# A change to a kernel

A Trainium2 kernel in Tile for eight cores. Each change is traced through the code before it is run; then its result is given, and at the end why.

## The inputs

From the reference program:

~~~python
kernel_name = 'mk_adj_preln_d4_adj_r2_f86ce2'
~~~

The reference program's inputs, by name, type and shape, before any split over the cores:

~~~text
x: bfloat16 [64, 128, 256]
adj: bfloat16 [64, 128, 128]
nodemask: bfloat16 [64, 128]
L0_gnn_Wqk: bfloat16 [256, 512]
L0_gnn_Wv: bfloat16 [256, 256]
L1_gnn_Wq_w: bfloat16 [256, 256]
L1_gnn_Wq_b: bfloat16 [256]
L1_gnn_Wk_w: bfloat16 [256, 256]
L1_gnn_Wk_b: bfloat16 [256]
L1_gnn_Wv_w: bfloat16 [256, 256]
L1_gnn_Wv_b: bfloat16 [256]
L2_gnn_w: bfloat16 [256, 256]
L2_gnn_a: bfloat16 [256]
L3_gnn_W1: bfloat16 [512, 256]
L3_gnn_b1: bfloat16 [512]
L3_gnn_gamma: bfloat16 [512]
L3_gnn_beta: bfloat16 [512]
L3_gnn_W2: bfloat16 [256, 512]
L3_gnn_b2: bfloat16 [256]
~~~

## The kernel

This version passes the check below. Parts that the changes do not touch are left out, as marked.

~~~python
import concourse.bass as bass
from concourse import mybir
from concourse.libnrt import CoreAddress, get_dma_mask_from_physical, logical_to_physical_core_id
ALL8 = ("core_a", "core_b", "hbm")
BF16 = mybir.dt.bfloat16
F32 = mybir.dt.float32
A = mybir.AluOpType
AF = mybir.ActivationFunctionType
EPS = 1e-5
G = 2
NG = 8 // G
D = 256
W = G * 128
SKEW = 4000
def input_shard_spec():
    return {"x": (ALL8, None, None), "adj": (ALL8, None, None), "nodemask": (ALL8, None)}
def flat(t):
    return t[:].rearrange("p a b -> p (a b)")
class Bank:
    def __init__(self, shape, dt):
        self.shape, self.dt = shape, dt
        self.left, self.end, self.slot, self.tile = 0, 0.0, None, None
    def __getitem__(self, idx):
        return self.tile[idx]
class Op:
    def __init__(self, idx, alts, group):
        self.idx, self.alts, self.group = idx, alts, group
        self.preds, self.succs, self.banks = set(), [], []
        self.prio = self.ready = 0.0
        self.eng = self.start = self.end = None
class Plan:
    TAIL = {"T": 200.0, "V": 170.0, "S": 190.0, "P": 130.0}
    SAME = {"T": 0.0, "V": 130.0, "S": 150.0, "P": 60.0}
    def __init__(self):
        self.ops, self.writer, self.readers, self.arrive, self.group = [], {}, {}, {}, 0
    def load(self, key, t):
        self.arrive[key] = t
    def add(self, alts, r=(), w=()):
        op = Op(len(self.ops), alts, self.group)
        for k in r:
            b = k[0] if isinstance(k, tuple) else k
            if k in self.writer:
                op.preds.add(self.writer[k])
            elif k in self.arrive:
                op.ready = max(op.ready, self.arrive[k])
            else:
                raise KeyError(k)
            if isinstance(b, Bank) and b not in op.banks:
                op.banks.append(b)
        for k in w:
            b = k[0] if isinstance(k, tuple) else k
            if isinstance(b, Bank) and b not in op.banks:
                op.banks.append(b)
            if k in self.writer:
                op.preds.add(self.writer[k])
            self.writer[k] = op
        op.preds.discard(op)
        for b in op.banks:
            b.left += 1
        for p in op.preds:
            p.succs.append(op)
        self.ops.append(op)
        return op
    @staticmethod
    def cost(eng, c, t):
        return c * (0.84 if t < 12000 else 0.53) if eng == "T" else c
    def order(self, skew):
        for op in reversed(self.ops):
            c = min(self.cost(e, a[0], 1e9) + self.TAIL[e] for e, a in op.alts.items())
            op.prio = c + max((s.prio for s in op.succs), default=0.0)
        free = {"T": 1000.0, "V": 500.0, "S": 1800.0, "P": 1400.0}
        slots = [0.0] * 8
        held = [False] * 8
        waiting = {op: len(op.preds) for op in self.ops}
        avail = [op for op in self.ops if not op.preds]
        done = []
        def ready_on(op, e):
            t = op.ready
            for p in op.preds:
                t = max(t, p.end + (self.SAME[e] if p.eng == e else self.TAIL[p.eng]))
            return t
        while avail:
            best = {}
            nslot = min((slots[k] for k in range(8) if not held[k]), default=None)
            for op in avail:
                new = [b for b in op.banks if b.slot is None]
                if new and nslot is None:
                    continue
                pick = None
                for e, a in op.alts.items():
                    t = max(free[e], ready_on(op, e), (nslot + 150.0) if new else 0.0)
                    f = t + self.cost(e, a[0], t) * LOAD[e] + self.TAIL[e]
                    if pick is None or f < pick[0]:
                        pick = (f, t, e)
                f, t, e = pick
                rank = op.prio - skew * op.group
                best.setdefault(e, []).append((t, -rank, op.idx, op))
            choice = None
            for e, cands in best.items():
                t0 = min(c[0] for c in cands)
                c = min((c for c in cands if c[0] <= t0 + LOOK), key=lambda c: (c[1], c[2]))
                if choice is None or c[0] < choice[0]:
                    choice = (c[0], e, c[3])
            assert choice is not None, "no PSUM bank can be freed"
            t, e, op = choice
            for b in op.banks:
                if b.slot is None:
                    k = min((k for k in range(8) if not held[k]), key=lambda k: slots[k])
                    b.slot, held[k] = k, True
            op.eng, op.start = e, t
            op.end = free[e] = t + self.cost(e, op.alts[e][0], t)
            for b in op.banks:
                b.left -= 1
                b.end = max(b.end, op.end + self.TAIL[e])
                if b.left == 0:
                    held[b.slot], slots[b.slot] = False, b.end
            avail.remove(op)
            done.append(op)
            for s in op.succs:
                waiting[s] -= 1
                if waiting[s] == 0:
                    avail.append(s)
        assert len(done) == len(self.ops)
        return sorted(done, key=lambda o: (o.start, o.idx))
LOAD = {"T": 1.0, "V": 2.5, "S": 1.8, "P": 1.0}
LOOK = 60.0
def kernel(tc, ins, outs):
    nc = tc.nc
    out = outs[0]
    V, S, P, T = nc.vector, nc.scalar, nc.gpsimd, nc.tensor
    POOL, SP = mybir.EngineType.Pool, mybir.EngineType.SP
    with (
        tc.tile_pool(name="const", bufs=1) as cp,
        tc.tile_pool(name="work", bufs=1) as wp,
        tc.tile_pool(name="psum", bufs=1, space=bass.MemoryType.PSUM) as pp,
    ):
        S.preload_act_table_set("exp_and_others")
        plan = Plan()
        def bank(dt=F32, n=512):
            return Bank([128, n], dt)
        def ctile(shape, name, dt=BF16):
            return cp.tile(shape, dt, name=name)
        def wtile(g, shape, name, dt=BF16):
            return wp.tile(shape, dt, name=f"{name}_{g}")
        def v_ps(n, ptr=0):
            return 65 + 1.042 * n + 60 * ptr
        def v_ps16(n):
            return 65 + 0.521 * n
        def v_fast(n, ptr=0):
            return 67 + 0.27 * n + 60 * ptr
        def v_tt(n):
            return 67 + 0.53 * n
        def a_ps(n, extra=0):
            return 52 + 0.835 * n + 93 * extra
        def a_sb(n, extra=0):
            return 94 + 0.835 * n + 93 * extra
        def p_z(n):
            return 315 + 0.83 * n
        def p_tt(n):
            return 145 + 1.87 * n
        VT = 70
        PT = 148
        xs, adjs = [], []
        for g in range(NG):
            xs.append(wtile(g, [128, G, D], "x0"))
            adjs.append(wtile(g, [128, G, 128], "adj"))
        clock = [1470.0]
        def arrived(key, nbytes):
            clock[0] += max(nbytes / 360.0, 50.0) + 15
            plan.load(key, clock[0] + 920)
        def load_group(g):
            nc.sync.dma_start(xs[g][:], ins["x"][g * G : (g + 1) * G].rearrange("g n d -> n g d"))
            arrived(("x0", g), G * 65536)
            nc.sync.dma_start(adjs[g][:], ins["adj"][g * G : (g + 1) * G].rearrange("g n m -> n g m"))
            arrived(("adj", g), G * 65536)
        def load_w(name, rows, cols):
            t = ctile([128, rows // 128, cols], "w_" + name)
            nc.sync.dma_start(t[:], ins[name][:, :].rearrange("(c p) n -> p c n", p=128))
            arrived(name, rows * cols * 2)
            return t
# ... lines 181 to 183 left out
        def load_row(name, n):
            t = rowbuf[:, used[0] : used[0] + n]
            nc.sync.dma_start(rowbuf[0:1, used[0] : used[0] + n], ins[name][:].rearrange("(o n) -> o n", o=1))
            used[0] += n
            arrived(name, 110000)
            return t
# ... lines 190 to 194 left out
        masks = ctile([G, NG, 128], "masks")
# ... lines 196 to 214 left out
        b2r = load_row("L3_gnn_b2", 256)
        def mm(cols, calls, r, w):
            plan.add({"T": (cols, calls)}, r, w)
        def dve(cost, fn, r, w):
            plan.add({"V": (cost, fn)}, r, w)
        def act(cost, fn, r, w):
            plan.add({"S": (cost, fn)}, r, w)
        def pool(cost, fn, r, w):
            plan.add({"P": (cost, fn)}, r, w)
        def evac(dst, src, n, r, w, relu=False, bf=False):
            if relu:
                fv = lambda: V.tensor_scalar(dst(), src(), 0.0, None, A.max)
            else:
                fv = lambda: V.tensor_copy(dst(), src())
            fs = lambda: S.activation(dst(), src(), AF.Relu if relu else AF.Copy)
            plan.add({"V": (v_ps16(n) if bf else v_ps(n), fv), "S": (a_ps(n), fs)}, r, w)
        def tr(dst, src):
            T.matmul(dst, src, ident[: src.shape[0], : src.shape[0]], is_transpose=True)
        ident = ctile([128, 128], "ident")
        def mk_ident():
            P.memset(ident[:], 1.0)
            P.affine_select(
                out=ident[:], in_=ident[:], compare_op=A.is_equal, fill=0.0, base=0,
                pattern=[[-1, 128]], channel_multiplier=1,
            )
        ones = ctile([128, 256], "ones")
# ... lines 241 to 244 left out
        mhot = ctile([128, NG, G, 128], "mhot")
        pool(800, lambda: P.memset(mhot[:], 0.0), [], ["mhot0"])
        def rep(src, n, rkey, name):
            t = ctile([128, n, 128], name)
            def f(e):
                def go():
                    for k in range(n):
                        e.tensor_copy(t[:, k, :], src[:, k : k + 1].to_broadcast([128, 128]))
                return go
            plan.add({"P": (240 * n, f(P)), "V": (200 * n, f(V))}, [rkey], [name])
            return t
        warm = bank()
        dummy = ctile([128, 512], "dummy")
        pool(300, lambda: P.memset(dummy[:], 0.0), [], ["dummy"])
        def f():
            for _ in range(6):
                T.matmul(warm[:], dummy[:, 0:128], dummy[:], start=True, stop=True)
        mm(6 * 512, f, ["dummy"], [warm])
        def prep_l0():
            wqkT = ctile([128, 4, 256], "wqkT")
            pt = bank(BF16, 1024)
            for h in range(2):
                def f(h=h):
                    for a in (2 * h, 2 * h + 1):
                        for d in range(2):
                            tr(pt[:, a * 256 + d * 128 : a * 256 + (d + 1) * 128], wqk[:, d, a * 128 : (a + 1) * 128])
# ... lines 271 to 274 left out
                )
            m0 = ctile([128, 2, 256], "m0")
            pm = bank()
            def f():
                for d in range(2):
                    for a in range(2):
                        T.matmul(pm[:, d * 256 : (d + 1) * 256], wqkT[:, a, d * 128 : (d + 1) * 128], wqkT[:, 2 + a, :], start=a == 0, stop=a == 1)
            mm(1024, f, [("wqkT", 0), ("wqkT", 1)], [pm])
            evac(lambda: flat(m0), lambda: pm[:], 512, [pm], ["m0"])
            m16 = ctile([G, NG, 128], "m16", F32)
            dve(335, lambda: V.tensor_scalar(m16[:], masks[:], 1.0 / 16.0, None, A.mult), ["masks"], ["m16"])
            pmk = bank(BF16, 1024)
            mm(30, lambda: tr(pmk[:, 0:8], mask8[:]), ["mask8", "ident"], [pmk])
            def f():
                for k in range(G):
                    V.tensor_copy(mhot[:, :, k, k], pmk[:, 0:8].rearrange("p (g k) -> p g k", k=G)[:, :, k])
            dve(140, f, [pmk, "mhot0"], ["mhot"])
            return dict(m0=m0, m16=m16)
        def prep_l1():
            m1 = ctile([128, 2, 256], "m1")
            pm = bank()
            def f():
                for d in range(2):
                    for o in range(2):
                        T.matmul(pm[:, d * 256 : (d + 1) * 256], wq1[:, o, d * 128 : (d + 1) * 128], wk1[:, o, :], start=o == 0, stop=o == 1)
            mm(1024, f, ["L1_gnn_Wq_w", "L1_gnn_Wk_w"], [pm])
            evac(lambda: flat(m1), lambda: pm[:], 512, [pm], ["m1"])
            wv1T = ctile([128, 2, 256], "wv1T")
            pt = bank(BF16, 1024)
            def f():
                for d in range(2):
                    for o in range(2):
                        tr(pt[:, d * 256 + o * 128 : d * 256 + (o + 1) * 128], wv1[:, o, d * 128 : (d + 1) * 128])
            mm(512, f, ["L1_gnn_Wv_w", "ident"], [pt])
            evac(lambda: flat(wv1T), lambda: pt[:, 0:512], 512, [pt], ["wv1T"], bf=True)
            pb = bank()
            def f():
                for o in range(2):
                    T.matmul(pb[:, o : o + 1], bqr[:, o * 128 : (o + 1) * 128], ones[:, 0:1], start=True, stop=True)
                    T.matmul(pb[:, 2 + o : 3 + o], bkr[:, o * 128 : (o + 1) * 128], ones[:, 0:1], start=True, stop=True)
            mm(160, f, ["L1_gnn_Wq_b", "L1_gnn_Wk_b", "ones"], [(pb, "col")])
            bcol = ctile([128, 4], "bcol")
            dve(VT, lambda: V.tensor_copy(bcol[:], pb[:, 0:4]), [(pb, "col")], ["bcol"])
            bqrep = rep(bcol, 2, "bcol", "bqrep")
            def f():
                for o in range(2):
                    T.matmul(pb[:, 256:512], bqrep[:, o, :], wk1[:, o, :], start=o == 0, stop=o == 1)
                for d in range(2):
                    for o in range(2):
                        T.matmul(pb[:, 8 + d : 9 + d], wq1[:, o, d * 128 : (d + 1) * 128], bcol[:, 2 + o : 3 + o], start=o == 0, stop=o == 1)
            mm(700, f, ["bcol", "bqrep", "L1_gnn_Wq_w", "L1_gnn_Wk_w"], [(pb, "cu")])
            def f():
                for o in range(2):
                    T.matmul(pb[:, 10:11], bqrep[:, o, :], bcol[:, 2 + o : 3 + o], start=o == 0, stop=o == 1)
            mm(80, f, ["bcol", "bqrep"], [(pb, "s")])
            crow = ctile([128, 256], "crow")
            dve(331, lambda: V.tensor_scalar(crow[:], pb[:, 256:512], 1.0 / 128.0, None, A.mult), [(pb, "cu")], ["crow"])
            ucol = ctile([128, 3], "ucol", F32)
            dve(VT, lambda: V.tensor_copy(ucol[:], pb[:, 8:11]), [(pb, "cu"), (pb, "s")], ["ucol"])
            pv = bank()
            mm(256, lambda: T.matmul(pv[:, 0:256], ones[:, 0:128], bvr, start=True, stop=True), ["ones", "L1_gnn_Wv_b"], [pv])
            bvb = ctile([128, 256], "bvb")
            evac(lambda: bvb[:], lambda: pv[:, 0:256], 256, [pv], ["bvb"])
            return dict(m1=m1, wv1T=wv1T, bvb=bvb, crow=crow, urep=rep(ucol, 2, "ucol", "urep"), scol=ucol[:, 2:3])
        def prep_l2():
            pa = bank()
            mm(256, lambda: T.matmul(pa[:, 0:256], ones[:, 0:128], ar, start=True, stop=True), ["ones", "L2_gnn_a"], [pa])
            wa = ctile([128, 2], "wa", F32)
            junk = ctile([128, 256], "junk_wa")
            for d in range(2):
                dve(
                    350,
                    lambda d=d: V.tensor_tensor_reduce(junk[:], w2[:, d, :], pa[:, 0:256], 1.0, 0.0, A.mult, A.add, wa[:, d : d + 1]),
                    [pa, "L2_gnn_w"], ["wa"],
                )
            return dict(warep=rep(wa, 2, "wa", "warep"))
        def prep_l3():
# ... lines 352 to 354 left out
                def f(d=d):
                    for h in range(4):
                        tr(pt[:, d * 512 + h * 128 : d * 512 + (h + 1) * 128], w31[:, h, d * 128 : (d + 1) * 128])
                mm(512, f, ["L3_gnn_W1", "ident"], [(pt, d)])
                evac(lambda d=d: w1T[:, d, :], lambda d=d: pt[:, d * 512 : (d + 1) * 512], 512, [(pt, d)], [("w1T", d)], bf=True)
            gsum = ctile([128, 2], "gsum", F32)
            bsum = ctile([128, 2], "bsum", F32)
            wg = ctile([128, 2, 512], "wg")
            wgc = ctile([128, 2, 512], "wgc")
            junk = ctile([128, 512], "junk_wg")
            pga, pbe = bank(), bank()
            mm(512, lambda: T.matmul(pga[:], ones[:, 0:128], gar, start=True, stop=True), ["ones", "L3_gnn_gamma"], [pga])
            mm(512, lambda: T.matmul(pbe[:], ones[:, 0:128], ber, start=True, stop=True), ["ones", "L3_gnn_beta"], [pbe])
            for o in range(2):
                dve(
                    610,
                    lambda o=o: V.tensor_tensor_reduce(wg[:, o, :], w32[:, o, :], pga[:], 1.0, 0.0, A.mult, A.add, gsum[:, o : o + 1]),
                    [pga, "L3_gnn_W2"], [("gsum", o)],
                )
                dve(VT, lambda o=o: V.tensor_scalar(gsum[:, o : o + 1], gsum[:, o : o + 1], 1.0 / 512.0, None, A.mult), [("gsum", o)], [("gmean", o)])
                dve(
                    263, lambda o=o: V.tensor_scalar(wgc[:, o, :], wg[:, o, :], gsum[:, o : o + 1], None, A.subtract),
                    [("gmean", o)], [("wgc", o)],
                )
            w2T = ctile([128, 4, 256], "w2T")
            pt2 = bank(BF16, 1024)
            for k in range(2):
                def f(k=k):
                    for h in (2 * k, 2 * k + 1):
                        for o in range(2):
                            tr(pt2[:, h * 256 + o * 128 : h * 256 + (o + 1) * 128], wgc[:, o, h * 128 : (h + 1) * 128])
                mm(512, f, [("wgc", 0), ("wgc", 1), "ident"], [(pt2, k)])
                evac(
                    lambda k=k: w2T[:, 2 * k : 2 * k + 2, :].rearrange("p a d -> p (a d)"),
# ... lines 389 to 398 left out
            def f():
                for o in range(2):
                    T.matmul(pbt[:, o * 128 : (o + 1) * 128], brep[:, o, :], ident[:], start=True, stop=True)
# ... lines 402 to 404 left out
            return dict(w1T=w1T, w2T=w2T, betaB=betaB)
        def normalize(g, L, x, xk, var, nmean, rk):
            rs = wtile(g, [128, G], f"rstd{L}", F32)
            nm = wtile(g, [128, G], f"nm{L}", F32)
# ... lines 409 to 411 left out
                {"P": (PT, lambda: P.tensor_tensor(nm[:], nmean[:], rs[:], A.mult)),
                 "V": (VT, lambda: V.tensor_tensor(nm[:], nmean[:], rs[:], A.mult))},
                [("rs", L, g)], [("nm", L, g)],
            )
            for i in range(G):
                a = lambda i=i: (z[:, i], x[:, i], rs[:, i : i + 1], nm[:, i : i + 1])
                def fp(a=a):
                    o, x_, r_, n_ = a()
                    P.tensor_scalar(o, x_, r_, n_, A.mult, A.add)
                def fv(a=a):
                    o, x_, r_, n_ = a()
                    V.tensor_scalar(o, x_, r_, n_, A.mult, A.add)
                def fs(a=a):
                    o, x_, r_, n_ = a()
                    S.activation(o, x_, AF.Identity, scale=r_, bias=n_)
                plan.add(
                    {"P": (p_z(D), fp), "V": (v_fast(D, 2), fv), "S": (a_sb(D, 2), fs)},
                    [xk(i), ("rs", L, g), ("nm", L, g)], [("z", L, g, i)],
                )
            return z
        def layernorm_first(g):
            x = xs[g]
            st = wtile(g, [128, G, 6], "bnst", F32)
            mv = wtile(g, [128, G, 2], "mv", F32)
            for i in range(G):
                dve(335, lambda i=i: V.bn_stats(st[:, i], x[:, i]), [("x0", g)], [("st", g, i)])
                dve(75, lambda i=i: V.bn_aggr(mv[:, i], st[:, i]), [("st", g, i)], [("mv", g, i)])
            nmean = wtile(g, [128, G], "nmean0", F32)
            var = wtile(g, [128, G], "var0", F32)
            dve(
                2 * VT,
                lambda: (V.tensor_scalar(var[:], mv[:, :, 1], EPS, None, A.add), V.tensor_scalar(nmean[:], mv[:, :, 0], -1.0, None, A.mult)),
                [("mv", g, i) for i in range(G)], [("var", 0, g)],
            )
            return normalize(g, 0, x, lambda i: ("x0", g), var, nmean, ("var", 0, g))
        def layernorm(g, L, x, s1, s2):
            nmean = wtile(g, [128, G], f"nmean{L}", F32)
            q = wtile(g, [128, G], f"q{L}", F32)
            var = wtile(g, [128, G], f"var{L}", F32)
            ks1 = [("x", L, g, i) for i in range(G)]
            dve(VT, lambda: V.tensor_scalar(nmean[:], s1[:], -1.0 / D, None, A.mult), ks1, [("nmean", L, g)])
            dve(VT, lambda: V.scalar_tensor_tensor(q[:], s1[:], 1.0 / D, nmean[:], A.mult, A.mult), [("nmean", L, g)], [("q", L, g)])
            dve(
                VT, lambda: V.scalar_tensor_tensor(var[:], q[:], EPS, s2[:], A.add, A.add),
                [("q", L, g)] + [("s2", L, g, i) for i in range(G)], [("var", L, g)],
            )
            return normalize(g, L, x, lambda i: ("x", L, g, i), var, nmean, ("var", L, g))
        def residual(g, L, src, scale, x, xk, r):
            xn = wtile(g, [128, G, D], f"x{L}")
            s1 = wtile(g, [128, G], f"s1_{L}", F32)
            s2 = wtile(g, [128, G], f"s2_{L}", F32)
            jk = wtile(g, [128, D], "sqjunk")
# ... lines 464 to 471 left out
                def fs(i=i):
                    S.activation(jk[:], xn[:, i], AF.Square, scale=1.0 / 16.0, accum_out=s2[:, i : i + 1])
                def fv(i=i):
                    V.tensor_tensor_reduce(jk[:], xn[:, i], xn[:, i], 1.0 / 256.0, 0.0, A.mult, A.add, s2[:, i : i + 1])
                plan.add({"S": (a_sb(D, 1), fs), "V": (345, fv)}, [("x", L, g, i)], [("s2", L, g, i)])
            return xn, s1, s2
        def transposed_relu(g, L, z):
            pt = bank(BF16, 1024)
            for i in range(G):
                def f(i=i):
                    for c in range(2):
                        tr(pt[:, c * W + i * 128 : c * W + (i + 1) * 128], z[:, i, c * 128 : (c + 1) * 128])
                mm(256, f, [("z", L, g, i), "ident"], [(pt, i)])
            hT = wtile(g, [128, 2, W], f"hT{L}")
            evac(lambda: flat(hT), lambda: pt[:, 0 : 2 * W], 2 * W, [(pt, i) for i in range(G)], [("hT", L, g)], relu=True, bf=True)
            return hT
# ... lines 488 to 490 left out
                def f(e=e):
                    o = pg[:, e * W : (e + 1) * W]
                    if bias_row is not None:
                        T.matmul(o, bias_row[:, e * 128 : (e + 1) * 128], ones[:, 0:W], start=True, stop=False)
                    for d in range(2):
                        T.matmul(o, m[:, d, e * 128 : (e + 1) * 128], hT[:, d, :], start=bias_row is None and d == 0, stop=d == 1)
# ... lines 497 to 500 left out
        def values(g, L, hT, w, wk, bias_row=None, bk=()):
            pv = bank()
            for i in range(G):
                def f(i=i):
                    o = pv[:, i * D : (i + 1) * D]
                    if bias_row is not None:
                        T.matmul(o, ones[:, 0:128], bias_row, start=True, stop=False)
                    for d in range(2):
                        T.matmul(o, hT[:, d, i * 128 : (i + 1) * 128], w[:, d, :], start=bias_row is None and d == 0, stop=d == 1)
                mm(2 * D + (D if bias_row is not None else 0), f, [("hT", L, g), wk, *bk], [(pv, i)])
            return pv
        def values_sb(g, L, *args):
            pv = values(g, L, *args)
            vs = wtile(g, [128, G, D], f"vs{L}")
            evac(lambda: flat(vs), lambda: pv[:], G * D, [(pv, i) for i in range(G)], [("vs", L, g)])
            return vs
        def graph_structure(g):
            a = adjs[g]
            pt = bank(BF16, 1024)
            def f():
                for i in range(G):
                    tr(pt[:, i * 128 : (i + 1) * 128], a[:, i, :])
            mm(W, f, [("adj", g), "ident"], [pt])
            aT = wtile(g, [128, G, 128], "aT")
            H = wtile(g, [128, G, 128], "H")
            HT = wtile(g, [128, G, 128], "HT")
            evac(lambda: flat(aT), lambda: pt[:, 0:W], W, [pt], [("aT", g)], bf=True)
            dve(135, lambda: V.tensor_scalar(H[:], a[:], 0.0, None, A.not_equal), [("adj", g)], [("H", g)])
            dve(135, lambda: V.tensor_scalar(HT[:], aT[:], 0.0, None, A.not_equal), [("aT", g)], [("HT", g)])
            pd = bank()
            def f():
                for i in range(G):
                    T.matmul(pd[:, i : i + 1], HT[:, i, :], aT[:, i, 0:1], start=True, stop=True)
                    T.matmul(pd[:, G + i : G + i + 1], H[:, i, :], ones[:, 0:1], start=True, stop=True)
                    T.matmul(pd[:, 2 * G + i : 2 * G + i + 1], aT[:, i, :], ones[:, 0:1], start=True, stop=True)
            mm(6 * 50, f, [("H", g), ("HT", g), ("aT", g), "ones"], [(pd, "d")])
            dd = wtile(g, [128, 3 * G], "dd", F32)
            dm = wtile(g, [128, 2 * G], "dm", F32)
            dn = wtile(g, [128, 2 * G], "dn", F32)
            dve(VT, lambda: V.tensor_copy(dd[:], pd[:, 0 : 3 * G]), [(pd, "d")], [("dd", g)])
            dve(VT, lambda: V.tensor_scalar(dm[:], dd[:, 0 : 2 * G], 1.2e-38, None, A.max), [("dd", g)], [("dm", g)])
            dve(94, lambda: V.reciprocal(dm[:], dm[:]), [("dm", g)], [("dr", g)])
            dve(VT, lambda: V.scalar_tensor_tensor(dn[:], dd[:, 0 : 2 * G], 0.0, dm[:], A.is_gt, A.mult), [("dr", g)], [("dn", g)])
            dg = wtile(g, [128, G, 128], "dg")
            BDHT = wtile(g, [128, G, 128], "BDHT")
# ... lines 546 to 548 left out
                    {"P": (340, lambda i=i: P.tensor_scalar(dg[:, i], ident[:], dn[:, i : i + 1], 1.0, A.mult, A.mult)),
                     "V": (163, lambda i=i: V.tensor_scalar(dg[:, i], ident[:], dn[:, i : i + 1], None, A.mult))},
# ... lines 551 to 554 left out
                def fs(c=c):
                    o, s_, p_ = c()
                    S.activation(o, s_, AF.Copy, scale=p_)
                def fv(c=c):
                    o, s_, p_ = c()
                    V.tensor_scalar(o, s_, p_, None, A.mult)
                plan.add({"S": (a_ps(128, 1), fs), "V": (v_ps(128, 1), fv)}, [(p2, i), ("dn", g)], [("BDHT", g, i)])
                mm(128, lambda i=i: T.matmul(p2[:, 256 + i * 128 : 256 + (i + 1) * 128], HT[:, i], BDHT[:, i], start=True, stop=True), [("BDHT", g, i), ("HT", g)], [(p2, "u", i)])
            TT = wtile(g, [128, G, 128], "TT")
            evac(lambda: flat(TT), lambda: p2[:, 256 : 256 + W], W, [(p2, "u", i) for i in range(G)], [("TT", g)])
            return aT, TT, dd[:, 2 * G : 3 * G]
        def layer0(g, z, aT, w):
# ... lines 567 to 569 left out
            for i in range(G):
                def f(i=i):
                    sl = slice(i * 128, (i + 1) * 128)
                    for d in range(2):
                        T.matmul(pS[:, sl], hT[:, d, sl], tT[:, d, sl], start=d == 0, stop=d == 1)
                mm(256, f, [("hT", 0, g), ("gT", 0, g)], [(pS, i)])
            prod = wtile(g, [128, G, 128], "prod")
            dve(335, lambda: V.tensor_tensor(flat(prod), pS[:, 0:W], flat(aT), A.mult), [(pS, 0), (pS, 1), ("aT", g)], [("prod", g)])
            def f():
                for i in range(G):
                    T.matmul(pS[:, 256:384], mhot[:, g, i, :], prod[:, i, :], start=i == 0, stop=i == G - 1)
            mm(256, f, [("prod", g), "mhot"], [(pS, "w")])
            wr = wtile(g, [G, 128], "wr", F32)
            mx = wtile(g, [G, 1], "mx", F32)
            e = wtile(g, [128, 128], "e")
            pool(200, lambda: P.memset(e[:], 0.0), [], [("e0", g)])
            ssum = wtile(g, [G, 1], "ssum", F32)
            rsum = wtile(g, [G, 1], "rsum", F32)
            dgs = wtile(g, [128, G], "dgs")
            pool(100, lambda: P.memset(dgs[:], 0.0), [], [("dgs0", g)])
            dve(
                210,
                lambda: V.tensor_tensor_reduce(wr[:], pS[0:G, 256:384], w["m16"][:, g, :], 1.0, -3e38, A.mult, A.max, mx[:, 0:1]),
                [(pS, "w"), "m16"], [("wr", g)],
            )
            dve(VT, lambda: V.tensor_scalar(mx[:], mx[:], -1.0, None, A.mult), [("wr", g)], [("mx", g)])
            act(390, lambda: S.activation(e[0:G, :], wr[:], AF.Exp, bias=mx[:, 0:1], accum_out=ssum[:, 0:1]), [("mx", g), ("wr", g), ("e0", g)], [("e", g)])
            dve(75, lambda: V.reciprocal(rsum[:], ssum[:]), [("e", g)], [("rsum", g)])
            dve(130, lambda: V.tensor_scalar(dgs[0:G, :], ident[0:G, 0:G], rsum[:, 0:1], None, A.mult), [("rsum", g), "ident", ("dgs0", g)], [("dgs", g)])
            mm(60, lambda: T.matmul(pS[:, 384 : 384 + G], e[:], dgs[:], start=True, stop=True), [("e", g), ("dgs", g)], [(pS, "p")])
            pv = values(g, 0, hT, wv0, "L0_gnn_Wv")
            return residual(
                g, 1, lambda i: pv[:, i * D : (i + 1) * D], lambda i: pS[:, 384 + i : 385 + i], xs[g],
                lambda i: ("x0", g), lambda i: [(pv, i), (pS, "p")],
            )
        def apply_attn(g, L, Em, vs, x, pd, num=None, xk=None):
            pO = bank()
            for i in range(G):
# ... lines 608 to 619 left out
            )
        def mask(g, L, E, aT):
            Em = wtile(g, [128, G, 128], f"Em{L}")
            plan.add(
                {"V": (v_tt(W), lambda: V.tensor_tensor(Em[:], E[:], aT[:], A.mult)),
                 "P": (p_tt(W), lambda: P.tensor_tensor(Em[:], E[:], aT[:], A.mult))},
                [("E", L, g), ("aT", g)], [("Em", L, g)],
            )
            return Em
        def layer1(g, aT, xss, w):
            z = layernorm(g, 1, *xss)
            hT = transposed_relu(g, 1, z)
            gT = proj_T(g, 1, hT, w["m1"], "m1", w["crow"], ["crow", "ones"])
            pS = bank()
            def f():
                for d in range(2):
                    T.matmul(pS[:, 0:W], w["urep"][:, d, :], hT[:, d, :], start=d == 0, stop=False, skip_group_check=True)
            mm(2 * W, f, [("hT", 1, g), "urep"], [(pS, "u")])
            def f():
                for i in range(G):
                    sl = slice(i * 128, (i + 1) * 128)
                    for d in range(2):
                        T.matmul(pS[:, sl], hT[:, d, sl], gT[:, d, sl], start=False, stop=d == 1, skip_group_check=True)
            mm(2 * W, f, [("hT", 1, g), ("gT", 1, g), (pS, "u")], [(pS, "S")])
            E = wtile(g, [128, G, 128], "E1")
            act(a_ps(W), lambda: S.activation(flat(E), pS[:, 0:W], AF.Exp, bias=w["scol"]), [(pS, "S"), "ucol"], [("E", 1, g)])
            Em = mask(g, 1, E, aT)
            vs = values_sb(g, 1, hT, w["wv1T"], "wv1T")
            x = xss[0]
            xb = wtile(g, [128, G, D], "xb")
            for i in range(G):
                plan.add(
                    {"P": (p_tt(D), lambda i=i: P.tensor_tensor(xb[:, i], x[:, i], w["bvb"][:], A.add)),
                     "V": (v_tt(D), lambda i=i: V.tensor_tensor(xb[:, i], x[:, i], w["bvb"][:], A.add))},
                    [("x", 1, g, i), "bvb"], [("xb", g, i)],
                )
            return apply_attn(g, 1, Em, vs, xb, pS, xk=lambda i: ("xb", g, i))
        def layer2(g, aT, xss, w, arow):
            z = layernorm(g, 2, *xss)
            hT = transposed_relu(g, 2, z)
            pA = bank()
            def f():
                for d in range(2):
                    T.matmul(pA[:, 0:W], w["warep"][:, d, :], hT[:, d, :], start=d == 0, stop=False, skip_group_check=True)
                for i in range(G):
                    sl = slice(i * 128, (i + 1) * 128)
                    for d in range(2):
                        T.matmul(pA[:, sl], hT[:, d, sl], w["warep"][:, d, :], start=False, stop=d == 1, skip_group_check=True)
            mm(4 * W, f, [("hT", 2, g), "warep"], [(pA, "S")])
            th = wtile(g, [128, W], "tanh", F32)
            lk = wtile(g, [128, W], "lk", F32)
            E = wtile(g, [128, G, 128], "E2")
            act(a_ps(W), lambda: S.activation(th[:], pA[:, 0:W], AF.Tanh, scale=0.125), [(pA, "S")], [("tanh", g)])
            dve(335, lambda: V.scalar_tensor_tensor(lk[:], th[:], 0.1, th[:], A.mult, A.max), [("tanh", g)], [("lk", g)])
            act(a_sb(W), lambda: S.activation(flat(E), lk[:], AF.Exp, scale=8.0), [("lk", g)], [("E", 2, g)])
            Em = mask(g, 2, E, aT)
            vs = values_sb(g, 2, hT, w2, "L2_gnn_w")
            return apply_attn(g, 2, Em, vs, xss[0], pA, arow)
        def layer3(g, xss, w, TT):
# ... lines 679 to 683 left out
                    {"V": (v_fast(D), lambda i=i: V.tensor_scalar(h[:, i], z[:, i], 0.0, None, A.max)),
                     "S": (a_sb(D), lambda i=i: S.activation(h[:, i], z[:, i], AF.Relu))},
# ... lines 686 to 690 left out
                    {"P": (p_tt(D), lambda i=i: P.tensor_tensor(xh[:, i], x[:, i], h[:, i], A.add)),
                     "V": (v_tt(D), lambda i=i: V.tensor_tensor(xh[:, i], x[:, i], h[:, i], A.add))},
# ... lines 693 to 696 left out
                def f(i=i):
                    for c in range(2):
                        T.matmul(pT[:, c * W + i * 128 : c * W + (i + 1) * 128], h[:, i, c * 128 : (c + 1) * 128], TT[:, i], start=True, stop=True)
# ... lines 700 to 703 left out
            for hh in range(2):
                pr = bank()
                def f(hh=hh, pr=pr):
                    for k in range(2):
                        hc = hh * 2 + k
                        o = pr[:, k * W : (k + 1) * W]
                        T.matmul(o, b1r[:, hc * 128 : (hc + 1) * 128], ones[:, 0:W], start=True, stop=False)
                        for d in range(2):
                            T.matmul(o, w["w1T"][:, d, hc * 128 : (hc + 1) * 128], th[:, d, :], start=False, stop=d == 1)
# ... lines 713 to 716 left out
                )
            rk = [("rT", g, 0), ("rT", g, 1)]
            pg = bank()
            for i in range(G):
                def f(i=i):
                    sl = slice(i * 128, (i + 1) * 128)
                    for hc in range(4):
                        T.matmul(pg[:, 256 + i : 257 + i], rT[:, hc, sl], ones[:, 0:1], start=hc == 0, stop=hc == 3)
                    for hc in range(4):
                        T.matmul(pg[:, sl], rT[:, hc, sl], rT[:, hc, sl], start=hc == 0, stop=hc == 3)
                mm(512 + 200, f, rk + ["ones"], [(pg, i)])
            ss = wtile(g, [128, G], "ss", F32)
            jg = wtile(g, [128, 128], "jg")
            nmu = wtile(g, [128, G], "nmu", F32)
            mq = wtile(g, [128, G], "mq", F32)
            for i in range(G):
                dve(
                    210,
                    lambda i=i: V.tensor_tensor_reduce(jg[:], pg[:, i * 128 : (i + 1) * 128], ident[:], 1.0 / 512.0, EPS, A.mult, A.add, ss[:, i : i + 1]),
                    [(pg, i), "ident"], [("ss", g, i)],
                )
            pgk = [(pg, i) for i in range(G)]
            dve(VT, lambda: V.tensor_scalar(nmu[:], pg[:, 256 : 256 + G], -1.0 / 512.0, None, A.mult), pgk, [("nmu", g)])
            dve(VT, lambda: V.scalar_tensor_tensor(mq[:], pg[:, 256 : 256 + G], 1.0 / 512.0, nmu[:], A.mult, A.mult), pgk + [("nmu", g)], [("mq", g)])
# ... lines 741 to 746 left out
                    {"V": (163, lambda i=i: V.tensor_scalar(TTs[:, i], TT[:, i], rs[:, i : i + 1], None, A.mult)),
                     "P": (340, lambda i=i: P.tensor_scalar(TTs[:, i], TT[:, i], rs[:, i : i + 1], 1.0, A.mult, A.mult)),
                     "S": (a_sb(128, 1), lambda i=i: S.activation(TTs[:, i], TT[:, i], AF.Copy, scale=rs[:, i : i + 1]))},
# ... lines 750 to 754 left out
                def f(i=i):
                    sl = slice(i * 128, (i + 1) * 128)
                    for hc in range(4):
                        T.matmul(pz[:, i * D : (i + 1) * D], rT[:, hc, sl], w["w2T"][:, hc, :], start=hc == 0, stop=hc == 3)
# ... lines 759 to 763 left out
                def f(i=i):
                    y = py[:, i * D : (i + 1) * D]
                    T.matmul(y, ones[:, 0:128], b2r, start=True, stop=False)
                    T.matmul(y, ident[:], xh[:, i], start=False, stop=False)
                    T.matmul(y, TT[:, i], w["betaB"][:], start=False, stop=False)
                    T.matmul(y, TTs[:, i], zz[:, i], start=False, stop=True)
# ... lines 770 to 801 left out
        plan.group = 0
# ... lines 803 to 806 left out
        for g in range(NG):
            plan.group = g
            zs.append(layernorm_first(g))
            gs.append(graph_structure(g))
        for g in range(NG):
            plan.group = g
            aT, TT, arow = gs[g]
            xss = layer0(g, zs[g], aT, p0)
            if preps is None:
                preps = prep_l1(), prep_l2(), prep_l3()
            xss = layer1(g, aT, xss, preps[0])
            xss = layer2(g, aT, xss, preps[1], arow)
            os_.append(layer3(g, xss, preps[2], TT))
        order = plan.order(SKEW)
        todo = {g: G for g in range(NG)}
        last = {op: k[1] for k, op in plan.writer.items() if isinstance(k, tuple) and k[0] == "o"}
        sends = sorted(
            (max(op.end for op, g2 in last.items() if g2 == g) + 100, g) for g in range(NG)
        )
        with tc.collective(replica_groups=[list(range(8))], shared_outs=[gath[:]], sems=NG) as cc:
            with tc.manual_schedule():
                for op in order:
                    while sends and op.start > sends[0][0]:
                        send(cc, sends.pop(0)[1])
                    for b in op.banks:
                        if b.tile is None:
                            b.tile = pp.tile(b.shape, b.dt, name=f"bank{b.slot}")
# ... lines 834 to 837 left out
~~~

## The check

Each version is built for the chip and then run in the instruction-level simulator with its race detector on. The run must end, and the outputs must be finite and agree with the reference within bounds. A version can fail by a data race, a semaphore race, a deadlock, NaN or inf, wrong values, a read of memory that it has not written, or a refusal by the build. The simulator fills memory that was never written with NaN and refuses most reads of bytes that still belong to an earlier tile. Tile gives a tile its slot at its first write; tiles of one tag take their slots in the order in which the code first writes them, while other ready work may be reordered; a deadlock over slots is found when the kernel is built.

## Change 1, to the kernel above

~~~diff
--- before.py
+++ after.py
@@ -1,3 +1,4 @@
+import random
 import concourse.bass as bass
 from concourse import mybir
 from concourse.libnrt import CoreAddress, get_dma_mask_from_physical, logical_to_physical_core_id
@@ -29,14 +30,13 @@
         self.prio = self.ready = 0.0
         self.eng = self.start = self.end = None
 class Plan:
-    TAIL = {"T": 200.0, "V": 170.0, "S": 190.0, "P": 130.0}
-    SAME = {"T": 0.0, "V": 130.0, "S": 150.0, "P": 60.0}
     def __init__(self):
         self.ops, self.writer, self.readers, self.arrive, self.group = [], {}, {}, {}, 0
     def load(self, key, t):
         self.arrive[key] = t
     def add(self, alts, r=(), w=()):
         op = Op(len(self.ops), alts, self.group)
+        op.name = str((w[0][0] if isinstance(w[0], tuple) else w[0]) if not isinstance((w[0][0] if isinstance(w[0], tuple) else w[0]), Bank) else "mm:" + str([k for k in r][:1]))[:22]
         for k in r:
             b = k[0] if isinstance(k, tuple) else k
             if k in self.writer:
@@ -62,39 +62,39 @@
         self.ops.append(op)
         return op
     @staticmethod
-    def cost(eng, c, t):
-        return c * (0.84 if t < 12000 else 0.53) if eng == "T" else c
-    def order(self, skew):
+    def cost(eng, c, rate=0.52):
+        return c * rate if eng == "T" else c
+    def order(self, skew, seed, filler):
+        rng = random.Random(seed)
         for op in reversed(self.ops):
-            c = min(self.cost(e, a[0], 1e9) + self.TAIL[e] for e, a in op.alts.items())
+            c = min(self.cost(e, a[0]) + 160.0 for e, a in op.alts.items())
             op.prio = c + max((s.prio for s in op.succs), default=0.0)
-        free = {"T": 1000.0, "V": 500.0, "S": 1800.0, "P": 1400.0}
-        slots = [0.0] * 8
-        held = [False] * 8
+        rank = {op: op.prio - skew * op.group + NOISE * rng.random() for op in self.ops}
+        free = {"T": 1000.0, "V": 2000.0, "S": 1800.0, "P": 1400.0}
+        slots, held = [0.0] * 8, [False] * 8
         waiting = {op: len(op.preds) for op in self.ops}
         avail = [op for op in self.ops if not op.preds]
         done = []
+        clock = PeClock()
         def ready_on(op, e):
             t = op.ready
             for p in op.preds:
-                t = max(t, p.end + (self.SAME[e] if p.eng == e else self.TAIL[p.eng]))
+                t = max(t, p.end + LAG[p.eng + e])
             return t
         while avail:
             best = {}
             nslot = min((slots[k] for k in range(8) if not held[k]), default=None)
             for op in avail:
-                new = [b for b in op.banks if b.slot is None]
+                new = any(b.slot is None for b in op.banks)
                 if new and nslot is None:
                     continue
                 pick = None
                 for e, a in op.alts.items():
-                    t = max(free[e], ready_on(op, e), (nslot + 150.0) if new else 0.0)
-                    f = t + self.cost(e, a[0], t) * LOAD[e] + self.TAIL[e]
+                    t = max(free[e], ready_on(op, e), (nslot + 50.0) if new else 0.0)
+                    f = t + (clock.peek(t, a[0]) if e == "T" else a[0]) * LOAD[e]
                     if pick is None or f < pick[0]:
                         pick = (f, t, e)
-                f, t, e = pick
-                rank = op.prio - skew * op.group
-                best.setdefault(e, []).append((t, -rank, op.idx, op))
+                best.setdefault(pick[2], []).append((pick[1], -rank[op], op.idx, op))
             choice = None
             for e, cands in best.items():
                 t0 = min(c[0] for c in cands)
@@ -103,15 +103,31 @@
                     choice = (c[0], e, c[3])
             assert choice is not None, "no PSUM bank can be freed"
             t, e, op = choice
+            if e == "T" and filler is not None and nslot is not None:
+                cols = clock.fill(free["T"], t)
+                if cols:
+                    k = min((k for k in range(8) if not held[k]), key=lambda k: slots[k])
+                    if slots[k] + 100 < free["T"]:
+                        f = Op(-1, {"T": (cols, None)}, op.group)
+                        f.name = "fill"
+                        f.eng, f.start = "T", free["T"]
+                        f.end = clock.run(free["T"], cols)
+                        b = Bank([128, 512], F32)
+                        b.slot = k
+                        f.banks = [b]
+                        f.alts["T"] = (cols, lambda b=b, cols=cols: filler(b, cols))
+                        slots[k] = f.end + 200
+                        done.append(f)
+                        t = max(t, f.end)
             for b in op.banks:
                 if b.slot is None:
                     k = min((k for k in range(8) if not held[k]), key=lambda k: slots[k])
                     b.slot, held[k] = k, True
             op.eng, op.start = e, t
-            op.end = free[e] = t + self.cost(e, op.alts[e][0], t)
+            op.end = free[e] = clock.run(t, op.alts[e][0]) if e == "T" else t + op.alts[e][0]
             for b in op.banks:
                 b.left -= 1
-                b.end = max(b.end, op.end + self.TAIL[e])
+                b.end = max(b.end, op.end + 190.0)
                 if b.left == 0:
                     held[b.slot], slots[b.slot] = False, b.end
             avail.remove(op)
@@ -120,8 +136,54 @@
                 waiting[s] -= 1
                 if waiting[s] == 0:
                     avail.append(s)
-        assert len(done) == len(self.ops)
         return sorted(done, key=lambda o: (o.start, o.idx))
+class PeClock:
+    TICK, FIRST, ENTRY = 3413.33, 1900.0, 3060
+    def __init__(self):
+        self.cols = {}
+    def tick(self, t):
+        return int((t - self.FIRST + self.TICK) // self.TICK)
+    def rate(self, k):
+        if self.cols.get(k - 1, 0) < self.ENTRY:
+            return 0.8333
+        return 0.42 if self.cols.get(k - 2, 0) < self.ENTRY else 0.516
+    def walk(self, t, cols, commit):
+        while cols > 0:
+            k = self.tick(t)
+            edge = self.FIRST + k * self.TICK
+            r = self.rate(k)
+            n = min(cols, (edge - t) / r)
+            if commit:
+                self.cols[k] = self.cols.get(k, 0) + n
+            if n < cols and n * r < 1e-6:
+                t = edge + 1e-3
+                continue
+            t += n * r
+            cols -= n
+            if cols > 1e-6:
+                t = edge + 1e-3
+            else:
+                break
+        return t
+    def peek(self, t, cols):
+        return cols * self.rate(self.tick(t))
+    def run(self, t, cols):
+        return self.walk(t, cols, True)
+    def fill(self, t0, t1):
+        if t1 - t0 < 350 or t0 > FILL_UNTIL:
+            return 0
+        k = self.tick(t0)
+        done = (t0 - (self.FIRST + (k - 1) * self.TICK)) / self.TICK
+        if self.cols.get(k, 0) > self.ENTRY * 1.1 * done + 300:
+            return 0
+        return min(512, int((t1 - t0 - 200) / self.rate(k)) // 64 * 64)
+LAG = {
+    "TT": 0.0, "TV": 200.0, "TS": 200.0, "TP": 200.0,
+    "VT": 165.0, "VV": 130.0, "VS": 135.0, "VP": 160.0,
+    "ST": 180.0, "SV": 150.0, "SS": 150.0, "SP": 180.0,
+    "PT": 120.0, "PV": 80.0, "PS": 85.0, "PP": 60.0,
+}
+SEED, NOISE, FILL_UNTIL = 0, 0.0, 45000.0
 LOAD = {"T": 1.0, "V": 2.5, "S": 1.8, "P": 1.0}
 LOOK = 60.0
 def kernel(tc, ins, outs):
@@ -255,7 +317,7 @@
             return t
         warm = bank()
         dummy = ctile([128, 512], "dummy")
-        pool(300, lambda: P.memset(dummy[:], 0.0), [], ["dummy"])
+        pool(455, lambda: P.memset(dummy[:], 0.0), [], ["dummy"])
         def f():
             for _ in range(6):
                 T.matmul(warm[:], dummy[:, 0:128], dummy[:], start=True, stop=True)
@@ -281,15 +343,13 @@
                         T.matmul(pm[:, d * 256 : (d + 1) * 256], wqkT[:, a, d * 128 : (d + 1) * 128], wqkT[:, 2 + a, :], start=a == 0, stop=a == 1)
             mm(1024, f, [("wqkT", 0), ("wqkT", 1)], [pm])
             evac(lambda: flat(m0), lambda: pm[:], 512, [pm], ["m0"])
-            m16 = ctile([G, NG, 128], "m16", F32)
-            dve(335, lambda: V.tensor_scalar(m16[:], masks[:], 1.0 / 16.0, None, A.mult), ["masks"], ["m16"])
             pmk = bank(BF16, 1024)
             mm(30, lambda: tr(pmk[:, 0:8], mask8[:]), ["mask8", "ident"], [pmk])
             def f():
                 for k in range(G):
-                    V.tensor_copy(mhot[:, :, k, k], pmk[:, 0:8].rearrange("p (g k) -> p g k", k=G)[:, :, k])
+                    V.tensor_scalar(mhot[:, :, k, k], pmk[:, 0:8].rearrange("p (g k) -> p g k", k=G)[:, :, k], 1.0 / 16.0, None, A.mult)
             dve(140, f, [pmk, "mhot0"], ["mhot"])
-            return dict(m0=m0, m16=m16)
+            return dict(m0=m0)
         def prep_l1():
             m1 = ctile([128, 2, 256], "m1")
             pm = bank()
@@ -328,7 +388,11 @@
                     T.matmul(pb[:, 10:11], bqrep[:, o, :], bcol[:, 2 + o : 3 + o], start=o == 0, stop=o == 1)
             mm(80, f, ["bcol", "bqrep"], [(pb, "s")])
             crow = ctile([128, 256], "crow")
-            dve(331, lambda: V.tensor_scalar(crow[:], pb[:, 256:512], 1.0 / 128.0, None, A.mult), [(pb, "cu")], ["crow"])
+            plan.add(
+                {"V": (331, lambda: V.tensor_scalar(crow[:], pb[:, 256:512], 1.0 / 128.0, None, A.mult)),
+                 "S": (266, lambda: S.activation(crow[:], pb[:, 256:512], AF.Copy, scale=1.0 / 128.0))},
+                [(pb, "cu")], ["crow"],
+            )
             ucol = ctile([128, 3], "ucol", F32)
             dve(VT, lambda: V.tensor_copy(ucol[:], pb[:, 8:11]), [(pb, "cu"), (pb, "s")], ["ucol"])
             pv = bank()
@@ -371,9 +435,10 @@
                     lambda o=o: V.tensor_tensor_reduce(wg[:, o, :], w32[:, o, :], pga[:], 1.0, 0.0, A.mult, A.add, gsum[:, o : o + 1]),
                     [pga, "L3_gnn_W2"], [("gsum", o)],
                 )
-                dve(VT, lambda o=o: V.tensor_scalar(gsum[:, o : o + 1], gsum[:, o : o + 1], 1.0 / 512.0, None, A.mult), [("gsum", o)], [("gmean", o)])
-                dve(
-                    263, lambda o=o: V.tensor_scalar(wgc[:, o, :], wg[:, o, :], gsum[:, o : o + 1], None, A.subtract),
+                dve(VT, lambda o=o: V.tensor_scalar(gsum[:, o : o + 1], gsum[:, o : o + 1], -1.0 / 512.0, None, A.mult), [("gsum", o)], [("gmean", o)])
+                plan.add(
+                    {"V": (263, lambda o=o: V.tensor_scalar(wgc[:, o, :], wg[:, o, :], gsum[:, o : o + 1], None, A.add)),
+                     "S": (615, lambda o=o: S.activation(wgc[:, o, :], wg[:, o, :], AF.Identity, bias=gsum[:, o : o + 1]))},
                     [("gmean", o)], [("wgc", o)],
                 )
             w2T = ctile([128, 4, 256], "w2T")
@@ -431,6 +496,17 @@
             return z
         def layernorm_first(g):
             x = xs[g]
+            if g >= 2:
+                s1 = wtile(g, [128, G], "s1_0", F32)
+                s2 = wtile(g, [128, G], "s2_0", F32)
+                jk = wtile(g, [128, D], "sqjunk")
+                for i in range(G):
+                    act(400, lambda i=i: S.activation(jk[:], x[:, i], AF.Copy, accum_out=s1[:, i : i + 1]), [("x0", g)], [("x", 0, g, i)])
+                    act(
+                        400, lambda i=i: S.activation(jk[:], x[:, i], AF.Square, scale=1.0 / 16.0, accum_out=s2[:, i : i + 1]),
+                        [("x0", g)], [("s2", 0, g, i)],
+                    )
+                return layernorm(g, 0, x, s1, s2)
             st = wtile(g, [128, G, 6], "bnst", F32)
             mv = wtile(g, [128, G, 2], "mv", F32)
             for i in range(G):
@@ -533,7 +609,7 @@
                     T.matmul(pd[:, i : i + 1], HT[:, i, :], aT[:, i, 0:1], start=True, stop=True)
                     T.matmul(pd[:, G + i : G + i + 1], H[:, i, :], ones[:, 0:1], start=True, stop=True)
                     T.matmul(pd[:, 2 * G + i : 2 * G + i + 1], aT[:, i, :], ones[:, 0:1], start=True, stop=True)
-            mm(6 * 50, f, [("H", g), ("HT", g), ("aT", g), "ones"], [(pd, "d")])
+            mm(150, f, [("H", g), ("HT", g), ("aT", g), "ones"], [(pd, "d")])
             dd = wtile(g, [128, 3 * G], "dd", F32)
             dm = wtile(g, [128, 2 * G], "dm", F32)
             dn = wtile(g, [128, 2 * G], "dn", F32)
@@ -582,15 +658,15 @@
             wr = wtile(g, [G, 128], "wr", F32)
             mx = wtile(g, [G, 1], "mx", F32)
             e = wtile(g, [128, 128], "e")
-            pool(200, lambda: P.memset(e[:], 0.0), [], [("e0", g)])
+            pool(135, lambda: P.memset(e[:], 0.0), [], [("e0", g)])
             ssum = wtile(g, [G, 1], "ssum", F32)
             rsum = wtile(g, [G, 1], "rsum", F32)
             dgs = wtile(g, [128, G], "dgs")
-            pool(100, lambda: P.memset(dgs[:], 0.0), [], [("dgs0", g)])
+            pool(30, lambda: P.memset(dgs[:], 0.0), [], [("dgs0", g)])
             dve(
                 210,
-                lambda: V.tensor_tensor_reduce(wr[:], pS[0:G, 256:384], w["m16"][:, g, :], 1.0, -3e38, A.mult, A.max, mx[:, 0:1]),
-                [(pS, "w"), "m16"], [("wr", g)],
+                lambda: V.tensor_tensor_reduce(wr[:], pS[0:G, 256:384], masks[:, g, :], 1.0, -3e38, A.mult, A.max, mx[:, 0:1]),
+                [(pS, "w"), "masks"], [("wr", g)],
             )
             dve(VT, lambda: V.tensor_scalar(mx[:], mx[:], -1.0, None, A.mult), [("wr", g)], [("mx", g)])
             act(390, lambda: S.activation(e[0:G, :], wr[:], AF.Exp, bias=mx[:, 0:1], accum_out=ssum[:, 0:1]), [("mx", g), ("wr", g), ("e0", g)], [("e", g)])
@@ -724,7 +800,7 @@
                         T.matmul(pg[:, 256 + i : 257 + i], rT[:, hc, sl], ones[:, 0:1], start=hc == 0, stop=hc == 3)
                     for hc in range(4):
                         T.matmul(pg[:, sl], rT[:, hc, sl], rT[:, hc, sl], start=hc == 0, stop=hc == 3)
-                mm(512 + 200, f, rk + ["ones"], [(pg, i)])
+                mm(512 + 110, f, rk + ["ones"], [(pg, i)])
             ss = wtile(g, [128, G], "ss", F32)
             jg = wtile(g, [128, 128], "jg")
             nmu = wtile(g, [128, G], "nmu", F32)
@@ -817,7 +893,9 @@
             xss = layer1(g, aT, xss, preps[0])
             xss = layer2(g, aT, xss, preps[1], arow)
             os_.append(layer3(g, xss, preps[2], TT))
-        order = plan.order(SKEW)
+        def filler(b, cols):
+            T.matmul(b[:, 0:cols], dummy[:, 0:128], dummy[:, 0:cols], start=True, stop=True)
+        order = plan.order(SKEW, SEED, filler)
         todo = {g: G for g in range(NG)}
         last = {op: k[1] for k, op in plan.writer.items() if isinstance(k, tuple) and k[0] == "o"}
         sends = sorted(
~~~

### Trace

**1. Hunks in order, no judgement.**
- `import random`; `TAIL` and `SAME` are removed; `op.name` is built from `w[0]`.
- `cost` takes a rate, `order` takes `skew, seed, filler`. The start values become T 1000, V 2000, S 1800, P 1400. Lags come from `LAG`, and the bank delay is 50.
- A filler block before a T op makes an unplanned `Op(-1, ...)` on a free PSUM slot `k`, with a new `Bank([128, 512], F32)`, tag `bank{k}`.
- `clock.run` gives T ends and `b.end` uses 190. `PeClock`, `LAG`, `SEED` and `FILL_UNTIL` are added.
- The `dummy` memset cost goes from 300 to 455.
- `m16` is removed, `mhot` is scaled by 1/16, and the reduce in `layer0` reads `masks`.
- `crow` and `wgc` may now run on S, and `gsum` is negated.
- `layernorm_first` for g >= 2 uses S sums into `s1_0`, `s2_0` and tag `sqjunk_g`.
- Some cost figures change; `filler` is defined over `dummy`; the `order` call changes.

**2. Naming and removed attributes.** `op.name` indexes `w[0]`. Every printed add has a non-empty `w`, either a string, a Bank or a tuple, and each form is handled. `TAIL` and `SAME` have no printed use left. `LAG` needs 16 pairs and lists TT through PP, all four rows of four. This closes.

**3. `PeClock.walk`: can it loop for ever?** At t=1000, `tick` is int((1000-1900+3413.33)//3413.33) = 0, so the edge is 1900 and `rate(0)` is 0.8333. For 512 columns n = min(512, 1080) = 512, t becomes 1426.6, and cols reaches 0, so it breaks. Across an edge, t becomes `edge + 1e-3`, whose tick is k+1, so each trip advances. It terminates.

**4. The first filler.** The guard is `if e == "T" and filler is not None and nslot is not None:`. Before any T op, `free["T"]` is 1000 and all slots are 0.0, so `nslot` is 0.0.

When can the first T op start? The warm-up op reads `"dummy"`, written by `pool(455, ...)`. Pool starts no earlier than 1400, so `dummy` ends no earlier than 1855, and with `LAG["PT"]` = 120 warm is ready at 1975 or later. Other printed T ops need loaded data, whose arrival is at least 1470 + 65 + 920 = 2455. An op in an omitted part that needs only Pool results starts after 1400 as well.

With t1 = 1975, `fill(1000, 1975)` gives a gap of 975, not below 350, and t0 is under 45000. `done` = 2513/3413 = 0.74; `cols.get(0, 0)` is 0 and not above 3060·1.1·0.74 + 300. The return is min(512, int(775/0.8333)//64·64) = min(512, 896) = 512. A later t1 gives 512 too, and even t1 = 1400 gives 192. So `cols` is not zero.

Then `slots[k] + 100 < free["T"]` is 100 < 1000, true. The filler gets `f.start = 1000` and is appended.

**5. Does anything order this filler behind the memset of `dummy`?** Its body is `T.matmul(b[:, 0:cols], dummy[:, 0:128], dummy[:, 0:cols], start=True, stop=True)`. The `Op` is made directly, not with `plan.add`, so `preds` is empty and no ready time is consulted. The sort is `sorted(done, key=lambda o: (o.start, o.idx))`. The filler has key (1000, -1). V ops start from 2000, S from 1800 and P from 1400, so it is the very first op of `order`. The only printed writer of `dummy` is `P.memset(dummy[:], 0.0)`, a plan op on P with start at least 1400, which is traced afterwards.

Could `dummy` be written outside the plan? The `ctile([128, 512], "dummy")` call only declares it and the next line queues the memset as a plan op. Could Tile reverse the pair? Dependencies follow traced accesses, so a write traced after the read is held behind it as a write-after-read. The body runs in the `tc.manual_schedule()` loop; its call lines 834 to 837 are left out, but they serve all ops. The read therefore meets bytes of `dummy` that nothing has written, and the tile has no slot from a first write. The PSUM result is never read, so no NaN need reach an output, but the read itself is at fault.

**6. Later fillers and slot order.** A later filler takes slot `k` with `slots[k] + 100 < free["T"]`, so the old tile's last op started earlier. Afterwards `slots[k] = f.end + 200`. The current op keeps a t from the old `nslot`, yet may now pick another slot whose `slots` value exceeds t. Starts rise except for the `LOOK` of 60, so a new tile could sort before the last access of the old one in a narrow window. That would be a possible ordering deadlock, not shown for any concrete op.

**7. `m16` to `masks`.** Old: mhot of ones, product with mask/16. New: mhot of 1/16, product with `masks[:, g, :]`, shape [G,128], matching `pS[0:G, 256:384]`. A factor 1/16 is exact in bf16, and one input only is in PSUM, as the Trainium skill's PSUM page asks of VectorE. `"masks"` was already a key that `m16` read. `mhot` is scaled by VectorE from PSUM to SBUF. Values hold.

**8. `gsum` sign and the S alternatives.** `gsum` becomes -mean, and `A.add` on V or `Identity` with bias on S gives wg - mean in both. Another reader of `gsum` could sit in lines 389 to 398 or 402 to 404, which are left out. `crow` on S is Copy with scale 1/128 from PSUM, legal by the Trainium skill's PSUM access table; the same-bank order is handled by Tile.

**9. `layernorm_first` for g = 2, 3.** `s1` is the sum of x, `s2` is the sum of x²/256. `layernorm` forms nmean = -s1/256, q = -(mean²), var = q + EPS + s2, which is correct. Keys `("x", 0, g, i)` and `("s2", 0, g, i)` are written before they are read. For tag `sqjunk_g`, all four first writes precede `var`, then z, hT and the residual's junk tile, so slots turn over in order. g = 0 and 1 keep `bn_stats`. The accumulators are F32.

**10. Weighing.** The rewritten math closes. The slot inversion of step 6 is only possible. Step 5 is fixed by constants: the first traced instruction of the plan multiplies `dummy` before its memset. It comes first and needs no unlucky schedule. The expected failure is a read of memory never written.

Verdict before the run: it reads memory that it has not written, or goes out of bounds (chance of passing: 7 in 100).

### Result

The version read memory that it had not written, or went out of bounds.

~~~text
concourse.bass_interp.WorkerFailure: Worker process crashed during simulation: 2 (exit code 1), 3 (exit code 1), 4 (exit code 1), 5 (exit code 1), 6 (exit code 1)
Worker 2 raised RuntimeError: Attempt to read data for sbuf tensor dummy_154 (id: 29) accessed memory that's uninitialized
(The other workers' errors are in this exception's `raised`, and on stderr.)
~~~

## Trying a fix

Step 5 of the trace found this fault. Worker 2's `dummy_154 (id: 29)` is the `dummy` that `filler` multiplies before its memset. A repair can make each filler start after `self.writer["dummy"]` ends; one guard covers every filler, whereas a changed start constant would cover only one schedule.

~~~diff
--- before.py
+++ after.py
@@ -104,5 +104,6 @@
             assert choice is not None, "no PSUM bank can be freed"
             t, e, op = choice
-            if e == "T" and filler is not None and nslot is not None:
+            zeroed = self.writer["dummy"].end
+            if e == "T" and filler is not None and nslot is not None and zeroed is not None and zeroed < free["T"]:
                 cols = clock.fill(free["T"], t)
                 if cols:
~~~

A filler starts at `free["T"]`, now later than the end of the memset, so the sort puts the memset first and Tile orders the read behind it. Fillers remain after that point. The schedule shifts, and the narrow bank inversion of step 6, or a reader of the negated `gsum` in the left-out lines, could still show. Both look less likely than a clean run. Chance of passing: 84 in 100.

The patched version passed the check.

The pass confirms that a filler starting after the planned end of the `dummy` memset is traced after its write; the patched version was not run on a chip. The patch cures the fault. It gives up fillers that would start before that end, the one at 1000 among them. Running the memset ahead of the loop over `order` would be another place to mend. No run tested the other hunks alone.

## Why change 1 failed

The trace order is the planned order, and Tile derives dependencies from traced accesses: a write traced after a read cannot come to precede it. Before the change every planned matmul passed through `plan.add`, whose keys made it start after the writers of its operands. The filler is built outside it and brought no such order.

On a chip the matmul would read stale bytes into a scratch bank whose result nothing printed reads, so only the checker objects; that is from the code, not run.

The trace in hindsight. Steps 4 and 5 decided it, and their arithmetic holds: the `done` value of 2513/3413 = 0.74, and 775/0.8333 = 930, whose multiple of 64 is 896, capped to 512.

Step 9 holds on the order of the junk tiles. The four S ops that write the first junk tile are the writers of `("x", 0, g, i)` and `("s2", 0, g, i)`; `nmean` reads the first pair of keys and `var` reads `q` and the second pair. A planned op starts only after its predecessors end, so all four precede `var`. From there the keys lead through z, hT and `pv` to the residual, though some links, such as the op that makes `rs`, lie in left-out lines.

Step 7 is false in "mhot of ones": the diagonal of `mhot` is filled from `pmk`, the transpose of `mask8`, so it holds values of `mask8` before the change and those values times 1/16 after it. The move of the factor 1/16 from `m16` to `mhot` still keeps the product.

Step 5 rested on the left-out loop body that calls the ops. The result settles the read of `dummy`. The pass of the patched version shows no failure from the slot inversion of step 6 in that schedule. Step 6 is false in "Starts rise except for the `LOOK` of 60": a filler starts at `free["T"]`, at least 350 before the op it is placed ahead of. The one at 1000 is made after the Pool op that writes `ident` was given a start of 1400 or later.

To carry over. When a scheduler change injects instructions outside the dependency graph, compute the earliest start it can give them and check that every operand's writer is emitted before that point.
